# Cross-attention block, then an expert-choice mixture of experts over its rows

A Trainium2 kernel in raw Bass, and a series of changes to it. Each change is traced through the code, then its result is given.

The attention half runs 16 blocks of two 128-token tiles through `steps`, a software pipeline in which each engine works on different stages of neighbouring blocks. PE writes scores, transposes, outputs and gate products into the eight banks of `ps`, and ACT and DVE read them out. Batch 0's expert choice, a 15-round threshold search followed by masks, prefix sums and a one-hot lookup of column 0, is threaded through steps 10 to 16, with its prefix sums and that lookup in bank 0, and batch 1's runs inside the experts' first turns, with its prefix sums in bank 7. The experts half loops over 16 columns of 16 hidden chunks: PE multiplies up and down, ACT applies Gelu, DVE splits operands into high and low parts, and Pool gathers rows and adds scaled results into `out` by indirect DMA. Only counting semaphores order the engines, so every wait value has to match the increments made before it.

## The inputs

The reference program's inputs, by name, type and shape:

~~~text
x: float32 [2, 2048, 512]
ctx_768: float32 [2, 77, 384]
L0_xattn_Wq: float32 [512, 512]
L0_xattn_Wk: float32 [384, 512]
L0_xattn_Wv: float32 [384, 512]
L0_xattn_Wo: float32 [512, 512]
L0_xattn_bo: float32 [512]
L0_ffn_gate_w: float32 [8, 512]
L0_ffn_w1: float32 [8, 512, 2048]
L0_ffn_w2: float32 [8, 2048, 512]
~~~

## The kernel

This version passes the check below. Parts that the changes do not touch are left out, as marked.

~~~python
import concourse.bass as bass
from concourse import mybir
from concourse.alu_op_type import AluOpType as ALU
from contextlib import ExitStack
F32 = mybir.dt.float32
F32R = mybir.dt.float32r
BF16 = mybir.dt.bfloat16
U32 = mybir.dt.uint32
ACT = mybir.ActivationFunctionType
AX = mybir.AxisListType
P = 128
B, S, D = 2, 2048, 512
H, HD = 8, 64
J, CK = 77, 384
E, F = 8, 2048
CAP = 2 * S // E
KD, KC, KF = D // P, CK // P, F // P
HJ = H * J
HALF = HJ // 2
MAIN, REST = 6 * J, 2 * J
PAIR = 2 * J
CH = [(c * P, min(P, HJ - c * P)) for c in range(-(-HJ // P))]
NCH = len(CH)
WC = NCH * P
TPB = 2
NT = S // P
NBLK = B * NT // TPB
COLS = B * E
CT = CAP // P
EPS = 1e-5
CAND = 3
ROUNDS = 15
NV = 5
def xattn_expert_choice(nc, x, ctx, wq, wk, wv, wo, bo, gate_w, w1, w2, out):
    xn2_rows = nc.dram_tensor("xn2_rows", (B * S, D), F32, kind="Internal").ap()
# ... lines 36 to 40 left out
    with top:
        def sb(scope, name, shape, dt=F32):
            return scope.enter_context(nc.sbuf_tensor(name, shape, dt))
        def sem(name):
            return top.enter_context(nc.semaphore(name))
# ... lines 46 to 60 left out
        XB = sb(top, "XB", [P, 2, TPB, D])
        XN = sb(top, "XN", [P, TPB, D])
# ... lines 63 to 71 left out
        ps = top.enter_context(nc.psum_tensor("ps", [P, 8, 512], F32))
# ... lines 73 to 99 left out
        G, GF = 4, KF // 4
# ... lines 101 to 105 left out
        AH = sb(attn, "AH", [P, B, KD, HJ], F32R)
        AL = sb(attn, "AL", [P, B, KD, HJ], F32R)
        BH = sb(attn, "BH", [P, B, NCH, D], F32R)
        BL = sb(attn, "BL", [P, B, NCH, D], F32R)
# ... lines 110 to 123 left out
        CONSTS = 9
# ... lines 125 to 286 left out
        XR = sb(tiles, "XR", [P, 2, TPB, D])
        PR = sb(tiles, "PR", [P, TPB, H, J])
# ... lines 289 to 307 left out
        FIRST, LAST = -1, NBLK
        LOOP = (4, NBLK // B + 2)
        def steps(eng, body):
            for i in range(FIRST, LOOP[0]):
                body(i, i % 2, i // 2, lambda n: 0 <= n < NBLK)
            with eng.Fori(LOOP[0] // 2, LOOP[1] // 2, 1) as k:
                for u in range(2):
                    body(2 * k + u, u, k, lambda n: True)
            for i in range(LOOP[1], LAST + 1):
                body(i, i % 2, i // 2, lambda n: 0 <= n < NBLK)
# ... lines 318 to 321 left out
        TAIL = CH[-1][1]
# ... lines 323 to 329 left out
        SLOTS = 3
        GATED = NBLK // B + 2
        CHOICE = GATED + ROUNDS // SLOTS
        def at(i, n):
            return isinstance(i, int) and i == n
        def round_at(i, slot):
            if not isinstance(i, int):
                return None
            k = (i - GATED) * SLOTS + slot - (SLOTS - 1)
            return k if 0 <= k < ROUNDS else None
# ... lines 340 to 342 left out
        BANK = (0, 7)
# ... lines 344 to 366 left out
        def dve_round(dve, b, k):
            n = b * ROUNDS + k + 1
            if k == 0:
                dve.wait_ge(v_gate, (b + 1) * (NBLK // B))
                if b == 0:
                    nc.vector.memset(chain[:], 1.0)
                    link(nc.vector.memset(hit[:, 0, 0, 0:1], 0.0))
                    nc.vector.memset(chain[:, :, 0:1], 0.0)
                for m in range(CAND):
                    nc.vector.memset(bits[:, :, m:m + 1], 2.0 ** (32 * m - 95))
                nc.vector.memset(thr[:], 0.0).then_inc(s_init, 1)
                dve.wait_ge(s_init, b + 1)
            else:
                dve_narrow(dve, b, k - 1)
                dve.wait_ge(s_thr, n - 1)
                dve.wait_ge(s_bits, n - 1)
            nc.vector.tensor_tensor(u32(cand), each_cand(u32(thr)), u32(bits), ALU.bitwise_or).then_inc(s_cand, 1)
            dve.wait_ge(s_cand, n)
            shape = [P, E, CAND, NT]
            nc.vector.tensor_tensor(hit[:], probs[:, b].unsqueeze(2).broadcast_to(shape),
                                    cand[:].unsqueeze(3).broadcast_to(shape), ALU.is_ge).then_inc(s_hit, 1)
            nc.vector.tensor_scalar(u32(bits), u32(bits), 2, None, ALU.logical_shift_right).then_inc(s_bits, 1)
            dve.wait_ge(s_hit, n)
            with nc.allow_low_precision(reason="counts up to 16 are exact in bfloat16"):
                nc.vector.tensor_reduce(cnt[:], hit[:].rearrange("p e m t -> p (e m) t"), AX.X,
                                        ALU.add).then_inc(s_cnt, 1)
        def pe_round(pe, b, k):
            pe.wait_ge(s_cnt, b * ROUNDS + k + 1)
            nc.tensor.matmul(choice(round_bank(b, k))[2], ones_bf[:], cnt[:], start=True, stop=True).then_inc(s_tot, 1)
        def dve_masks(dve, b):
            dve_narrow(dve, b, ROUNDS - 1)
            dve.wait_ge(s_thr, (b + 1) * ROUNDS)
            nc.vector.tensor_tensor(tied[:], probs[:, b], spread(thr), ALU.is_equal)
            link(nc.vector.tensor_tensor(above[:], probs[:, b], spread(thr), ALU.is_gt))
            with nc.allow_low_precision(reason="counts up to 16 are exact in bfloat16"):
                nc.vector.tensor_reduce(cnt[:, 0:E], above[:], AX.X, ALU.add).then_inc(s_mask, 1)
        def pe_before(pe, b, m):
            pe.wait_ge(s_mask, 2 * b + m + 1)
            inside, sums, counts, _ = choice(BANK[b])
            if m == 0:
                nc.tensor.matmul(counts[:, 0:E], ones_bf[:], cnt[:, 0:E], start=True, stop=True)
            flat = (tied, chosen)[m][:].rearrange("p c t -> p (c t)")
            nc.tensor.matmul(inside, before_bf[:], flat, start=True, stop=True)
            nc.tensor.matmul(sums, ones_bf[:], flat, start=True, stop=True).then_inc(s_before, 1)
        def dve_places(dve, b, m):
            dve.wait_ge(s_before, 2 * b + m + 1)
            inside, sums, _, _ = choice(BANK[b])
            link(nc.vector.tensor_tensor_scan(run[:].rearrange("p c t -> p (c t)"),
                                              chain[:].rearrange("p c t -> p (c t)"), sums, 0.0, ALU.mult, ALU.add))
            link(nc.vector.tensor_tensor(run2[:], run[:], sums.rearrange("p (c t) -> p c t", t=NT), ALU.subtract))
            nc.vector.tensor_tensor(place[:], run2[:], inside.rearrange("p (c t) -> p c t", t=NT),
                                    ALU.add).then_inc(s_placed, 1)
            dve.wait_ge(s_placed, 2 * b + m + 1)
        def dve_chosen(dve, b):
            dve.wait_ge(s_before, 2 * b + 1)
            nc.vector.tensor_scalar(room[:], choice(BANK[b])[2][:, 0:E], -1.0, float(CAP), ALU.mult, ALU.add)
            dve_places(dve, b, 0)
            link(nc.vector.tensor_tensor(q1[:], place[:], spread(room), ALU.is_lt))
            link(nc.vector.tensor_tensor(q2[:], q1[:], tied[:], ALU.mult))
            nc.vector.tensor_tensor(chosen[:], q2[:], above[:], ALU.add).then_inc(s_mask, 1)
        def dve_gate_parts(b):
            prob = probs[:, b]
            link(nc.vector.tensor_copy(gp[0][:], prob))
            link(nc.vector.tensor_tensor(rest1[:], prob, gp[0][:], ALU.subtract))
            link(nc.vector.tensor_copy(gp[1][:], rest1[:]))
            link(nc.vector.tensor_tensor(rest2[:], rest1[:], gp[1][:], ALU.subtract))
            link(nc.vector.tensor_copy(gp[2][:], rest2[:]))
        def dve_rows(dve, b):
# ... lines 435 to 443 left out
            link(nc.vector.tensor_scalar(row[:, b], q2[:], -1.0, None, ALU.add))
        def dve_vals(b, e0, e1):
            n0, n1 = e0 * NT, e1 * NT
            shape = [P, n1 - n0, CT]
            def each(t):
                return t.unsqueeze(2).broadcast_to(shape)
            quarters = inq[:].rearrange("p c t q -> p (c t) q")[:, n0:n1, :]
            link(nc.vector.tensor_tensor(quarters, each(quarter[:].rearrange("p c t -> p (c t)")[:, n0:n1]),
                                         quarter_iota[:].unsqueeze(1).broadcast_to(shape), ALU.is_equal))
            numbers = [part_iota[:].broadcast_to([P, n1 - n0]), tile_iota[:, b].rearrange("p e t -> p (e t)")[:, n0:n1],
                       *(g[:].rearrange("p c t -> p (c t)")[:, n0:n1] for g in gp)]
            for v, number in enumerate(numbers):
                last = nc.vector.tensor_tensor(vals[:, b, e0:e1, :, v, :].rearrange("p c t q -> p (c t) q"),
                                               quarters, each(number), ALU.mult)
            last.then_inc(s_vals, 1)
        rows_flat = row[:].rearrange("p b c t -> p (b c t)")
        vals_flat = vals[:].rearrange("p b c t v q -> p (b c t v q)")
        flat_idx = tok_idx[:].rearrange("p c q -> p (c q)")
        flat_gate = tok_gate[:].rearrange("p c q -> p (c q)")
        def dve_one_hot(c):
            shape = [P, NT, P]
            nc.vector.tensor_tensor(hot[:], rows_flat[:, bass.ds(c * NT, NT)].unsqueeze(2).broadcast_to(shape),
                                    col_iota[:].unsqueeze(1).broadcast_to(shape), ALU.is_equal).then_inc(h_hot, 1)
        def pe_lookup(pe, c, bank):
            pe.wait_ge(h_hot, c + 1)
            for t in range(NT):
                last = nc.tensor.matmul(choice(bank)[3], hot[:, t, :],
                                        vals_flat[:, bass.ds(c * (NT * NV * CT) + t * NV * CT, NV * CT)],
                                        start=(t == 0), stop=(t == NT - 1))
            last.then_inc(h_used, 1)
        def dve_found(dve, c, bank):
            dve.wait_ge(h_used, c + 1)
            nc.vector.tensor_copy(found[:].rearrange("p v q -> p (v q)"), choice(bank)[3]).then_inc(h_found, 1)
            dve.wait_ge(h_found, c + 1)
            nc.vector.tensor_tensor(fsum[:], found[:, 2, :], found[:, 3, :], ALU.add).then_inc(h_fsum, 1)
            nc.vector.scalar_tensor_tensor(out=flat_idx[:, bass.ds(c * CT, CT)], in0=found[:, 1, :], scalar=float(P),
                                           in1=found[:, 0, :], op0=ALU.mult, op1=ALU.add)
            dve.wait_ge(h_fsum, c + 1)
            nc.vector.tensor_tensor(flat_gate[:, bass.ds(c * CT, CT)], fsum[:], found[:, 4, :],
                                    ALU.add).then_inc(h_idx, 1)
        f_raw = [sem(f"f_raw{i}") for i in range(2)]
        f_hh = sem("f_hh")
        f_passed = sem("f_passed")
        f_out = sem("f_out")
        (f_w1h, f_w2h, f_w1l, f_w2l, f_up, f_gelu, f_h, f_down, f_gidx, f_sidx, f_tr, f_eTh, f_eTl, f_ya, f_yd,
         f_yfree) = (sem(f"f_{n}") for n in
                     "w1h w2h w1l w2l up gelu h down gidx sidx tr eTh eTl ya yd yfree".split())
        f_rows = sem("f_rows")
        f_scat = sem("f_scat")
        w1_g = w1.rearrange("e (k p) f -> e p k f", p=P)
        w2_g = w2.rearrange("e (k p) d -> e p k d", p=P)
        def passed(eng, sem, value):
            eng.wait_ge(sem, value)
            eng.sem_inc(f_passed, 1)
        def sp_weights(sp, i, e, g, wait):
# ... lines 499 to 503 left out
        def sp_attention(sp):
            def step(i, u, half, has):
# ... lines 506 to 512 left out
                for kind, n in lanes:
# ... lines 514 to 525 left out
                    else:
                        to1, to2, done = out_blk[n], xn2_blk[n], sp.snap(n + 1)
                        sp.wait_ge(v_x1, done)
                        sp.dma_start(to1, X1[:, u]).then_inc(d_x1[u], 16)
                        sp.wait_ge(a_xn2, done)
                        sp.dma_start(to2, XN2[:, u]).then_inc(d_xn2[u], 16)
            def has_(has, n):
                return has(n) if isinstance(n, int) else True
            def early(i, n, k):
                return n >= k if isinstance(n, int) else True
            for i in range(-2, 4):
                if i == -1:
                    sp.wait_ge(p_fold, len(folds))
                step(i, i % 2, i // 2, lambda n: 0 <= n < NBLK)
            with sp.Fori(2, NBLK // 2 - 2, 1) as k:
# ... lines 541 to 548 left out
        def pool_rstd(pool, mv, ve, rs, nb, ready, mid, scaled, done, used, n):
            pool.wait_ge(ready, n + 1)
            if not isinstance(n, int) or n > 0:
                pool.wait_ge(used, n)
            pool.tensor_tensor(nb[:], mv[:, :, 0], minus_c[:], ALU.mult)
            pool.tensor_tensor(ve[:], mv[:, :, 1], eps_c[:], ALU.add).then_inc(mid, 1)
            pool.wait_ge(mid, n + 1)
            pool.tensor_tensor(rs[:], ve[:], pow_c[:], ALU.pow).then_inc(scaled, 1)
            pool.wait_ge(scaled, n + 1)
            pool.tensor_tensor(nb[:], nb[:], rs[:], ALU.mult).then_inc(done, 1)
        def pool_gather(pool, i, first):
            if not first:
                passed(pool, f_rows, i * CT * 16)
            pool.wait_ge(h_idx, i + 1)
            pool.tensor_copy(gidx[:], flat_idx[:, bass.ds(i * CT, CT)]).then_inc(f_gidx, 1)
            passed(pool, f_gidx, i + 1)
            if first:
                pool.wait_ge(a_xn, NBLK)
                for u in range(2):
                    pool.wait_ge(d_xn2[u], 16 * NBLK // B // 2)
            else:
                passed(pool, f_tr, i * KD)
            src = xn2_rows[0:S, :] if first else xn2_rows
            for c in range(CT):
                pool.indirect_dma_start(out=rows_in[:, c, :], out_offset=None, in_=src,
                                        in_offset=bass.IndirectOffsetOnAxis(ap=gidx[:, c:c + 1], axis=0),
                                        ).then_inc(f_rows, 16)
        def pool_attention(pool):
            def step(i, u, half, has):
# ... lines 578 to 588 left out
                if has(i):
                    for t in range(TPB):
                        pool.wait_ge(v_rec, 2 * i + t + 1)
                        over = srec[:, t * H:(t + 1) * H].unsqueeze(2).broadcast_to([P, H, J])
                        pool.tensor_tensor(PR[:, t], PR[:, t], over, ALU.mult).then_inc(g_prob, 1)
            steps(pool, step)
        def act_gate_exp(act, n):
            act.wait_ge(v_gsub, n + 1)
            nc.scalar.activation(gexp[:], gsub[:], ACT.Exp).then_inc(a_gexp, 1)
        def act_xn2T(act, n):
            act.wait_ge(p_xn2T, n + 1)
            nc.scalar.activation(xn2T[:], ps[:, 6:8, :], ACT.Copy).then_inc(a_xn2T, 1)
        def act_normalise(act, src, rs, nb, dst, ready, done, n):
            act.wait_ge(ready, n + 1)
            for t in range(TPB):
                last = nc.scalar.activation(dst[:, t, :], src[:, t, :], ACT.Identity, bias=nb[:, t:t + 1],
                                            scale=rs[:, t:t + 1])
            last.then_inc(done, 1)
        def act_xTh(act, n):
            act.wait_ge(p_xT, n + 1)
            nc.scalar.activation(xTh[:], ps[:, 6:8, :], ACT.Copy).then_inc(a_xTh, 1)
        def act_attention(act):
            def exp(i, t):
                act.wait_ge(v_nmax, 2 * i + t + 1)
                for h in range(H):
                    last = nc.scalar.activation(PR[:, t, h, :], tile_scores(t)[:, h // 4, h % 4, :], ACT.Exp,
                                                bias=nmax[:, t, h:h + 1], scale=HD ** -0.5,
                                                accum_out=ssum[:, t * H + h:t * H + h + 1])
                last.then_inc(a_exp, 1)
            def step(i, u, half, has):
                if has(i - 1):
                    act.wait_ge(p_pT, i)
                    nc.scalar.activation(pTh[0:TAIL, :, NCH - 1, :], tails, ACT.Copy).then_inc(a_tails, 1)
                    nc.scalar.activation(pTh[:, :, 0:NCH - 1, :],
                                         ps[:, 6:8, :].rearrange("p t (c q) -> p t c q", q=P),
                                         ACT.Copy).then_inc(a_pTh, 1)
                if has(i - 3):
                    act_gate_exp(act, i - 3)
# ... lines 627 to 630 left out
                if has(i - 2):
                    if not isinstance(i, int) or i >= 4:
                        act.wait_ge(d_xn2[u], 16 * half - 16)
                    act_normalise(act, X1[:, u], rs2, nb2, XN2[:, u], g_nb2, a_xn2, i - 2)
                if has(i):
                    exp(i, 1)
                if has(i + 2):
                    act_normalise(act, XB[:, u], rs1, nb1, XN, g_nb1, a_xn, i + 2)
                if has(i - 2):
                    act_xn2T(act, i - 2)
            steps(act, step)
        def stats(src, st, done):
            for t in range(TPB):
                last = nc.vector.bn_stats(st[:, t, :], src[:, t, :])
            last.then_inc(done, 1)
        def aggregate(st, mv, done):
            for t in range(TPB):
                last = nc.vector.bn_aggr(mv[:, t, :], st[:, t, :])
            last.then_inc(done, 1)
        def dve_gate_scores(dve, n, scores):
            dve.wait_ge(p_g, n + 1)
            nc.vector.tensor_reduce(gmax[:], scores, AX.X, ALU.max).then_inc(v_gmax, 1)
            dve.wait_ge(v_gmax, n + 1)
            nc.vector.tensor_tensor(gsub[:], scores, gmax[:].unsqueeze(2).broadcast_to([P, TPB, E]),
                                    ALU.subtract).then_inc(v_gsub, 1)
        def dve_gate(dve, n):
            dve.wait_ge(a_gexp, n + 1)
            nc.vector.tensor_reduce(gsum[:], gexp[:], AX.X, ALU.add).then_inc(v_gsum, 1)
            dve.wait_ge(v_gsum, n + 1)
            nc.vector.reciprocal(grec[:], gsum[:]).then_inc(v_grec, 1)
            dve.wait_ge(v_grec, n + 1)
            b, pair = n // (NBLK // B), n % (NBLK // B) if isinstance(n, int) else n & (NBLK // B - 1)
            flat = probs[:].rearrange("p b e t -> p (b e t)")
            for t in range(TPB):
                to = b * (E * NT) + pair * TPB + t
                last = nc.vector.tensor_scalar(flat[:, bass.ds(to, E, step=NT)], gexp[:, t, :],
                                               grec[:, t:t + 1], None, ALU.mult)
            last.then_inc(v_gate, 1)
        def dve_x1(dve, n, u, stored):
            dve.wait_ge(p_o, n + 1)
            dve.wait_ge(g_xr, n + 1)
            if stored is not None:
                dve.wait_ge(d_x1[u], stored)
            nc.vector.tensor_tensor(X1[:, u], ps[:, 4:6, :], XR[:, u], ALU.add).then_inc(v_x1, 1)
        def dve_xTl(dve, n):
            dve.wait_ge(a_xTh, n + 1)
            nc.vector.tensor_tensor(xTl[:], ps[:, 6:8, :], xTh[:].bitcast(F32), ALU.subtract).then_inc(v_xTl, 1)
        def dve_attention(dve):
            def maximum(i, t):
                dve.wait_ge(p_s, 2 * i + t + 1)
                nc.vector.tensor_reduce(smax[:, t, :].rearrange("p (s h) -> p s h", s=2), tile_scores(t),
                                        AX.X, ALU.max).then_inc(v_max, 1)
                dve.wait_ge(v_max, 2 * i + t + 1)
                nc.vector.tensor_scalar(nmax[:, t, :], smax[:, t, :], -HD ** -0.5, None,
                                        ALU.mult).then_inc(v_nmax, 1)
            def step(i, u, half, has):
                if round_at(i, 0) is not None:
                    dve_round(dve, 0, round_at(i, 0))
                if at(i, CHOICE + 1):
                    dve_chosen(dve, 0)
                    dve_places(dve, 0, 1)
                    dve_rows(dve, 0)
                    dve_vals(0, 0, 1)
                    dve_one_hot(0)
                if has(i - 1):
                    dve.wait_ge(a_tails, i)
                    nc.vector.tensor_tensor(pTl[0:TAIL, :, NCH - 1, :], tails,
                                            pTh[0:TAIL, :, NCH - 1, :].bitcast(F32),
                                            ALU.subtract).then_inc(v_tails, 1)
                    dve.wait_ge(a_pTh, i)
                    nc.vector.tensor_tensor(pTl[:, :, 0:NCH - 1, :],
                                            ps[:, 6:8, :].rearrange("p t (c q) -> p t c q", q=P),
                                            pTh[:, :, 0:NCH - 1, :].bitcast(F32), ALU.subtract).then_inc(v_pTl, 1)
                if round_at(i, 1) is not None:
                    dve_round(dve, 0, round_at(i, 1))
                if at(i, CHOICE + 1):
                    dve_found(dve, 0, BANK[0])
                if has(i - 3):
                    dve_gate_scores(dve, i - 3, gate_sc)
                if has(i - 2):
                    dve_x1(dve, i - 2, u, 16 * half - 16 if not isinstance(i, int) or i >= 4 else None)
                if has(i):
                    maximum(i, 0)
                if has(i - 2):
                    dve.wait_ge(v_x1, i - 1)
                    stats(X1[:, u], st2, v_st2)
                if has(i + 2):
                    dve.wait_ge(d_x[u], 16 * half + 32)
# ... lines 719 to 723 left out
                elif has(i - 2):
                    dve.wait_ge(v_st2, i - 1)
                if has(i - 2):
                    aggregate(st2, mv2, v_mv2)
                if has(i + 2):
                    dve.wait_ge(v_st1, i + 3)
                if has(i):
                    maximum(i, 1)
                if has(i + 2):
                    aggregate(st1, mv1, v_mv1)
                if has(i - 3):
                    dve_gate(dve, i - 3)
                if transposed(i, has):
                    dve_xTl(dve, i + 1)
                if has(i):
                    for t in range(TPB):
                        dve.wait_ge(a_exp, 2 * i + t + 1)
                        nc.vector.reciprocal(srec[:, t * H:(t + 1) * H],
                                             ssum[:, t * H:(t + 1) * H]).then_inc(v_rec, 1)
                if round_at(i, 2) is not None:
                    dve_round(dve, 0, round_at(i, 2))
                if at(i, GATED + 1):
                    dve_gate_parts(0)
                if at(i, CHOICE):
                    dve_masks(dve, 0)
            steps(dve, step)
            dve_x1(dve, NBLK - 1, (NBLK - 1) % 2, 16 * (NBLK // 2 - 1))
            dve.wait_ge(v_x1, NBLK)
            stats(X1[:, (NBLK - 1) % 2], st2, v_st2)
            dve.wait_ge(g_nb2, NBLK - 1)
            dve.wait_ge(v_st2, NBLK)
            aggregate(st2, mv2, v_mv2)
        def pe_xT():
# ... lines 757 to 760 left out
            last.then_inc(p_xT, 1)
        def pe_gate(scores):
            for t in range(TPB):
                for dk in range(KD):
                    last = nc.tensor.matmul(scores[:, t, :], xn2T[:, t, dk * P:(dk + 1) * P], gwT[:, dk, :],
                                            start=(dk == 0), stop=(dk == KD - 1))
            last.then_inc(p_g, 1)
        def pe_xn2T(u):
            for t in range(TPB):
                for dk in range(KD):
                    last = nc.tensor.transpose(ps[:, 6 + t, dk * P:(dk + 1) * P],
                                               XN2[:, u, t, dk * P:(dk + 1) * P], ident[:])
            last.then_inc(p_xn2T, 1)
        def pe_attention(pe):
            def three(psum, pairs, **kw):
# ... lines 776 to 780 left out
                return last
            def second_norm(i, u, has):
                pe.wait_ge(a_xn2, i - 1)
                if has(i + 1):
                    pe.wait_ge(v_xTl, i + 2)
                pe_xn2T(u)
            def step(i, u, half, has):
                if round_at(i - 1, 2) is not None:
                    pe_round(pe, 0, round_at(i - 1, 2))
                if at(i, CHOICE + 1):
                    pe_before(pe, 0, 0)
                if has(i - 1):
                    pe.wait_ge(g_prob, 2 * i - 1)
                    if has(i - 3):
                        pe.wait_ge(a_xn2T, i - 2)
                    elif has(i):
                        pe.wait_ge(v_xTl, i + 1)
# ... lines 798 to 804 left out
                    last.then_inc(p_pT, 1)
                if has(i - 3):
                    pe.wait_ge(a_xn2T, i - 2)
                    pe_gate(gate_sc)
                if round_at(i, 0) is not None:
                    pe_round(pe, 0, round_at(i, 0))
                if at(i, CHOICE + 1):
                    pe_before(pe, 0, 1)
                    pe.wait_ge(s_vals, 1)
                    pe_lookup(pe, 0, BANK[0])
                if at(i, 0):
                    pe.wait_ge(e_lo, len(folds))
                if has(i):
                    pe.wait_ge(v_xTl, i + 1)
                    if isinstance(i, int):
                        batch = i // (NBLK // B)
# ... lines 821 to 825 left out
                    for t in range(TPB):
                        for part in range(2):
                            if has(i - 1) and (t, part) == (0, 1):
                                pe.wait_ge(v_tails, i)
                            if has(i - 3) and (t, part) == (1, 1):
                                pe.wait_ge(v_gsub, i - 2)
                            if round_at(i, 1) is not None and (t, part) == (1, 1):
                                pe_round(pe, 0, round_at(i, 1))
                            last = three(ps[:, 2 * t + part, 0:HALF],
                                         [(xTh[:, t, dk * P:(dk + 1) * P], xTl[:, t, dk * P:(dk + 1) * P],
                                           fh[:, bass.ds(base[dk] + part * HALF, HALF)],
                                           fl[:, bass.ds(base[dk] + part * HALF, HALF)])
                                          for dk in range(KD)])
                        last.then_inc(p_s, 1)
                if transposed(i, has):
                    pe.wait_ge(a_xn, i + 2)
# ... lines 842 to 844 left out
                if has(i - 1):
# ... lines 846 to 857 left out
                        last = three(ps[:, 4 + t, :],
                                     [(pTh[0:k, t, c, :], pTl[0:k, t, c, :],
                                       fh[0:k, bass.ds(base[c], D)], fl[0:k, bass.ds(base[c], D)])
                                      for c, (_, k) in enumerate(CH)])
                        if t == 0 and has(i - 2) and not at(i, NBLK):
                            second_norm(i, u, has)
                    last.then_inc(p_o, 1)
                elif has(i - 2):
                    second_norm(i, u, has)
                if at(i, CHOICE + 1):
                    second_norm(i, u, has)
            steps(pe, step)
        tiles.close()
        attn.close()
        ffn = ExitStack()
        SLOTS1, SLOTS2 = 4, 8
# ... lines 874 to 882 left out
        Y = sb(ffn, "Y", [P, CT, D])
        flat_eTh = eTh[:].rearrange("p b k n -> p (b k n)")
        flat_eTl = eTl[:].rearrange("p b k n -> p (b k n)")
        EB = KD * CAP
        def columns(eng, body):
            body(0, True)
            body(1, True)
            with eng.Fori(2, COLS - 1, 1) as i:
                body(i, True)
            body(COLS - 1, False)
        ROUNDS_AT = range(2, 2 + ROUNDS)
        CHOICE_AT = ROUNDS_AT[-1] + 1
        LOOKUP = 3
        TURNS = tuple(range(KF // 2, KF, 2))
        def sp_experts(sp):
            for g in range(2, G):
                sp_weights(sp, 0, 0, g, True)
            with sp.Fori(1, COLS, 1) as i:
                for g in range(G):
                    sp_weights(sp, i, i & (E - 1), g, True)
        def pool_experts(pool):
            def body(i, more):
                if more:
                    pool_gather(pool, i + 1, False)
                pool.tensor_copy(sidx[:], flat_idx[:, bass.ds(i * CT, CT)]).then_inc(f_sidx, 1)
                passed(pool, f_sidx, i + 1)
                for c in range(CT):
                    if c < CT // 2:
                        passed(pool, f_yd, i * (CT // 2) + c + 1)
                    else:
                        passed(pool, f_ya, i * (CT // 2) + c - CT // 2 + 1)
                    pool.indirect_dma_start(out=out_rows,
                                            out_offset=bass.IndirectOffsetOnAxis(ap=sidx[:, c:c + 1], axis=0),
                                            in_=Y[:, c, :], in_offset=None, compute_op=ALU.add,
                                            ).then_inc(f_scat, 16)
                passed(pool, f_scat, (i + 1) * CT * 16)
                pool.sem_inc(f_yfree, 1)
            pool_rstd(pool, mv2, ve2, rs2, nb2, v_mv2, g_ve2, g_rs2, g_nb2, a_xn2, NBLK - 1)
            for u in range(2):
                pool.wait_ge(d_xn2[u], 16 * NBLK // 2)
                pool.wait_ge(d_x1[u], 16 * NBLK // 2)
            columns(pool, body)
        def act_experts(act):
            def weights(i, f, wait1, wait2):
                g, j = divmod(f, GF)
                if j == 0:
                    act.wait_ge(f_raw[g % 2], 64 * i + 32 * (g // 2 + 1))
                if wait1 is not None:
                    act.wait_ge(f_up, wait1)
                nc.scalar.activation(w1h[:, f % SLOTS1], w1_raw[:, g % 2, :, j * P:(j + 1) * P],
                                     ACT.Copy).then_inc(f_w1h, 1)
                if wait2 is not None:
                    act.wait_ge(f_down, wait2)
                nc.scalar.activation(w2h[:, f % SLOTS2], w2_raw[:, g % 2, j, :], ACT.Copy).then_inc(f_w2h, 1)
            def token_chunk(i, k, bank):
                act.wait_ge(f_tr, i * KD + k + 1)
                half = (i & 1) * EB
                nc.scalar.activation(flat_eTh[:, bass.ds(half + k * CAP, CAP)], ps[:, bank, :],
                                     ACT.Copy).then_inc(f_eTh, 1)
            def body(i, more):
                for f in range(KF):
                    if f + 2 < KF:
                        weights(i, f + 2, i * KF + f - 1 if f >= 2 else None,
                                i * KF + f - 5 if f >= 6 else None)
                    elif more:
                        weights(i + 1, f + 2 - KF, i * KF + f - 1, i * KF + f - 5)
                    act.wait_ge(f_up, i * KF + f + 1)
                    if f >= 2:
                        act.wait_ge(f_h, i * KF + f - 1)
                    nc.scalar.activation(hf[:, f % 2, :], ps[:, 4 + f % 2, :], ACT.Gelu).then_inc(f_gelu, 1)
                    if at(i, 0) and f == 0:
                        act_gate_exp(act, NBLK - 2)
                        act_xn2T(act, NBLK - 1)
                    if at(i, 0) and f == 2:
                        act_gate_exp(act, NBLK - 1)
                    if more and f - 1 in TURNS:
                        token_chunk(i + 1, TURNS.index(f - 1), 6)
                act.wait_ge(f_yfree, i + 1)
                for c in range(CT // 2, CT):
                    if c < CT - 1:
                        act.wait_ge(f_out, i * (CT - 1) + c + 1)
                    else:
                        act.wait_ge(f_down, (i + 1) * KF)
                    nc.scalar.activation(Y[:, c, :], ps[:, c, :], ACT.Copy,
                                         scale=flat_gate[:, bass.ds(i * CT + c, 1)]).then_inc(f_ya, 1)
            act.wait_ge(p_o, NBLK)
            for f in range(2):
                weights(0, f, None, None)
            u = (NBLK - 1) % 2
            act.wait_ge(d_xn2[u], 16 * (NBLK // 2 - 1))
            act_normalise(act, X1[:, u], rs2, nb2, XN2[:, u], g_nb2, a_xn2, NBLK - 1)
            for k in range(KD):
                token_chunk(0, k, k)
            columns(act, body)
        def dve_experts(dve):
            def weights(f, n):
                g, j = divmod(f, GF)
                dve.wait_ge(f_w1h, n + 1)
                nc.vector.tensor_tensor(w1l[:, f % SLOTS1], w1_raw[:, g % 2, :, j * P:(j + 1) * P],
                                        w1h[:, f % SLOTS1].bitcast(F32), ALU.subtract).then_inc(f_w1l, 1)
                dve.wait_ge(f_w2h, n + 1)
                nc.vector.tensor_tensor(w2l[:, f % SLOTS2], w2_raw[:, g % 2, j, :],
                                        w2h[:, f % SLOTS2].bitcast(F32), ALU.subtract).then_inc(f_w2l, 1)
            def token_chunk(i, k, bank):
                dve.wait_ge(f_eTh, i * KD + k + 1)
                at = bass.ds((i & 1) * EB + k * CAP, CAP)
                nc.vector.tensor_tensor(flat_eTl[:, at], ps[:, bank, :], flat_eTh[:, at].bitcast(F32),
                                        ALU.subtract).then_inc(f_eTl, 1)
            def body(i, more):
                for f in range(KF):
                    if f + 2 < KF or more:
                        weights((f + 2) % KF, i * KF + f + 2)
                    dve.wait_ge(f_gelu, i * KF + f + 1)
                    if f >= 4:
                        dve.wait_ge(f_down, i * KF + f - 3)
                    nc.vector.tensor_copy(hh[:, f % 4], hf[:, f % 2, :]).then_inc(f_hh, 1)
                    dve.wait_ge(f_hh, i * KF + f + 1)
                    nc.vector.tensor_tensor(hl[:, f % 4], hf[:, f % 2, :], hh[:, f % 4].bitcast(F32),
                                            ALU.subtract).then_inc(f_h, 1)
                    if more and f == LOOKUP - 2:
                        dve_one_hot(i + 1)
                    if more and f == LOOKUP:
                        dve_found(dve, i + 1, BANK[1])
                    if at(i, 0) and f == 0:
                        dve_gate(dve, NBLK - 2)
                        dve_vals(0, 1, E)
                    if at(i, 0) and f == 1:
                        dve_gate_scores(dve, NBLK - 1, gate_sc7)
                    if at(i, 0) and f == 2:
                        dve_gate(dve, NBLK - 1)
                    q = i * KF + f if isinstance(i, int) else None
                    if q in ROUNDS_AT:
                        dve_round(dve, 1, q - ROUNDS_AT[0])
                    if q == CHOICE_AT:
                        dve_masks(dve, 1)
                    if q == CHOICE_AT + 2:
                        dve_chosen(dve, 1)
                    if q == CHOICE_AT + 4:
                        dve_places(dve, 1, 1)
                        dve_rows(dve, 1)
                    if q == CHOICE_AT + 5:
                        dve_gate_parts(1)
                    if q == CHOICE_AT + 6:
                        dve_vals(1, 0, E)
                    if more and f - 1 in TURNS:
                        token_chunk(i + 1, TURNS.index(f - 1), 6)
                dve.wait_ge(f_yfree, i + 1)
                for c in range(CT // 2):
                    dve.wait_ge(f_out, i * (CT - 1) + c + 1)
                    nc.vector.tensor_scalar(Y[:, c, :], ps[:, c, :], flat_gate[:, bass.ds(i * CT + c, 1)],
                                            None, ALU.mult).then_inc(f_yd, 1)
            dve.sem_inc(f_yfree, 1)
            for f in range(2):
                weights(f, f)
            dve_gate_scores(dve, NBLK - 2, gate_sc7)
            for k in range(KD):
                token_chunk(0, k, k)
            columns(dve, body)
        def pe_experts(pe):
            def transposes(i, k, bank):
                if k == 0:
                    pe.wait_ge(f_rows, 16 * CT * (i + 1))
                if bank == 6:
                    pe.wait_ge(f_eTl, i * KD + k)
                for c in range(CT):
                    last = nc.tensor.transpose(ps[:, bank, c * P:(c + 1) * P],
                                               rows_in[:, c, k * P:(k + 1) * P], ident[:])
                last.then_inc(f_tr, 1)
            def up(i, f):
                pe.wait_ge(f_w1l, i * KF + f + 1)
                if f == 0:
                    pe.wait_ge(f_eTl, (i + 1) * KD)
                if at(i, 0) and f == 0:
                    pe.wait_ge(v_x1, NBLK)
                if f >= 2:
                    pe.wait_ge(f_gelu, i * KF + f - 1)
                for k in range(KD):
                    chunk = bass.ds(halves[0] + k * CAP, CAP)
# ... lines 1061 to 1066 left out
            def down(i, f):
                pe.wait_ge(f_h, i * KF + f + 1)
                pe.wait_ge(f_w2l, i * KF + f + 1)
                for c in range(CT):
                    th, tl = (t[:, f % 4, c * P:(c + 1) * P] for t in (hh, hl))
                    wh, wl = w2h[:, f % SLOTS2, :], w2l[:, f % SLOTS2, :]
                    nc.tensor.matmul(ps[:, c, :], th, wh, start=(f == 0), stop=False)
                    nc.tensor.matmul(ps[:, c, :], th, wl, start=False, stop=False)
                    last = nc.tensor.matmul(ps[:, c, :], tl, wh, start=False, stop=(f == KF - 1))
                    if f == KF - 1 and c < CT - 1:
                        last.then_inc(f_out, 1)
                last.then_inc(f_down, 1)
            halves = [0]
            def body(i, more):
                halves[0] = (i & 1) * EB if isinstance(i, int) else pe.snap((i & 1) * EB)
                for f in range(KF):
                    up(i, f)
                    q = i * KF + f if isinstance(i, int) else None
                    if at(i, 0) and f == 0:
                        pe.wait_ge(a_xn2, NBLK)
                        pe.wait_ge(v_gsub, NBLK - 1)
                        pe_xn2T((NBLK - 1) % 2)
                    if at(i, 0) and f == 1:
                        pe.wait_ge(a_xn2T, NBLK)
                        pe_gate(gate_sc7)
                    if q is not None and q - 1 in ROUNDS_AT:
                        pe_round(pe, 1, q - 1 - ROUNDS_AT[0])
                    if more and f == LOOKUP:
                        pe_lookup(pe, i + 1, BANK[1])
                    if q == CHOICE_AT + 1:
                        pe_before(pe, 1, 0)
                    if q == CHOICE_AT + 3:
                        pe_before(pe, 1, 1)
                    if f >= 2:
                        down(i, f - 2)
                    if more and f in TURNS:
                        transposes(i + 1, TURNS.index(f), 6)
                for f in range(KF - 2, KF):
                    down(i, f)
            pe.wait_ge(a_xn2T, NBLK - 1)
            pe_gate(gate_sc7)
            pe.wait_ge(v_gsub, NBLK - 2)
            for k in range(KD):
                transposes(0, k, k)
            columns(pe, body)
        with nc.Block() as block:
            @block.sync
            def _(sp):
                sp_setup(sp)
                sp_attention(sp)
                sp_experts(sp)
# ... lines 1118 to 1138 left out
_INS = ['x', 'ctx_768', 'L0_xattn_Wq', 'L0_xattn_Wk', 'L0_xattn_Wv', 'L0_xattn_Wo', 'L0_xattn_bo', 'L0_ffn_gate_w',
        'L0_ffn_w1', 'L0_ffn_w2']
def kernel(**inputs):
# ... lines 1142 to 1147 left out
    for name in _INS:
        a = _np.ascontiguousarray(inputs[name])
        arrays[f"in_{name}_dram"] = a
        args.append(nc.dram_tensor(f"in_{name}_dram", a.shape, _mybir.dt.from_np(a.dtype), kind="ExternalInput").ap())
    out = nc.dram_tensor("out_dram", (B, S, D), _mybir.dt.float32, kind="ExternalOutput").ap()
# ... lines 1153 to 1156 left out
~~~

## The check

Each version is built for the chip and then run in the instruction-level simulator with its race detector on. The run must end, and the outputs must be finite and agree with the reference within bounds. A version can fail by a data race (a PSUM bank conflict among them), a semaphore race, a deadlock, NaN or inf, wrong values, a read of memory that it has not written, or a refusal by the build. The simulator fills memory that was never written with NaN and refuses most reads of bytes that still belong to an earlier tile.

## Change 1, to the kernel above

~~~diff
--- before.py
+++ after.py
@@ -906,11 +906,9 @@
                     pool_gather(pool, i + 1, False)
                 pool.tensor_copy(sidx[:], flat_idx[:, bass.ds(i * CT, CT)]).then_inc(f_sidx, 1)
                 passed(pool, f_sidx, i + 1)
+                passed(pool, f_ya, i + 1)
+                passed(pool, f_yd, i + 1)
                 for c in range(CT):
-                    if c < CT // 2:
-                        passed(pool, f_yd, i * (CT // 2) + c + 1)
-                    else:
-                        passed(pool, f_ya, i * (CT // 2) + c - CT // 2 + 1)
                     pool.indirect_dma_start(out=out_rows,
                                             out_offset=bass.IndirectOffsetOnAxis(ap=sidx[:, c:c + 1], axis=0),
                                             in_=Y[:, c, :], in_offset=None, compute_op=ALU.add,
~~~

The change replaces the Pool engine's per-chunk waits on f_yd and f_ya before each scatter of Y with one wait on each semaphore, at i + 1, ahead of the scatter loop. Two things are to be checked: whether f_ya and f_yd at i + 1 imply that every Y[:, c, :] of column i is written, and whether f_yfree is raised only after all of column i's scatters have landed.

In each column DVE writes Y[:, 0, :] and Y[:, 1, :], and ACT writes Y[:, 2, :] and Y[:, 3, :]. Each of these four instructions carries its own `.then_inc(f_yd, 1)` or `.then_inc(f_ya, 1)`. Both semaphores therefore gain CT // 2 = 2 per column, and column i is complete at 2 * (i + 1).

Pool now waits for i + 1. In column 0, f_yd >= 1 proves only chunk 0. f_ya >= 1 follows f_out >= 3, so PE has finished chunk 1's sum, but that says nothing of DVE's second `tensor_scalar`. The scatter with c = 1 is issued and reads Y[:, 1, :] with no order against the DVE write of it. From column 1 on, earlier columns alone supply 2 * i >= i + 1, so the waits show nothing of column i.

For f_yfree, `passed(pool, f_scat, (i + 1) * CT * 16)` still precedes `pool.sem_inc(f_yfree, 1)`. Four scatters of 16 make 64 per column, so Y is released only after all have landed. That place holds, but the scatter's read of Y races with DVE's write.

Verdict: it fails with a data race.

Result: the version failed with a data race.

~~~text
RaceCondition: Single-core race (core 0)
READ(Y) without proper synchronization with prior op WRITE(Y) which is DVE instruction #760, but this READ is only synchronized with DVE instructions through #759. The current op is SDMA packets on SWDGE queue 0 (qPoolDynamic) engines 0,1,2,3,4,5,6,7,8,9,10,11,12,13,14,15 (#9 on engine 0).
Prior Instruction I-3182 : DVE TensorScalarPtr wait:S[f_out]>=2 out=[dt.float32@Y_set+512:[[2048, 128], [1, 512]]] in=[dt.float32@ps_set+512:[[4096, 128], [1, 512]], dt.float32@tok_gate_set+1:[[64, 128], [1, 1]]] op0=AluOpType.mult reverse0=False op1=AluOpType.bypass reverse1=False apply_transpose=False is_tensor_scalar_addr=False is_scalar_tensor_tensor=False is_tensor_tensor_scan=False negate_second_output=False  update:S[f_yd]++1
[cut]
~~~

## Change 2, to the kernel above

~~~diff
--- before.py
+++ after.py
@@ -484,7 +484,6 @@
         f_raw = [sem(f"f_raw{i}") for i in range(2)]
         f_hh = sem("f_hh")
         f_passed = sem("f_passed")
-        f_out = sem("f_out")
         (f_w1h, f_w2h, f_w1l, f_w2l, f_up, f_gelu, f_h, f_down, f_gidx, f_sidx, f_tr, f_eTh, f_eTl, f_ya, f_yd,
          f_yfree) = (sem(f"f_{n}") for n in
                      "w1h w2h w1l w2l up gelu h down gidx sidx tr eTh eTl ya yd yfree".split())
@@ -906,16 +905,14 @@
                     pool_gather(pool, i + 1, False)
                 pool.tensor_copy(sidx[:], flat_idx[:, bass.ds(i * CT, CT)]).then_inc(f_sidx, 1)
                 passed(pool, f_sidx, i + 1)
+                passed(pool, f_ya, i + 1)
+                passed(pool, f_yd, i + 1)
                 for c in range(CT):
-                    if c < CT // 2:
-                        passed(pool, f_yd, i * (CT // 2) + c + 1)
-                    else:
-                        passed(pool, f_ya, i * (CT // 2) + c - CT // 2 + 1)
                     pool.indirect_dma_start(out=out_rows,
                                             out_offset=bass.IndirectOffsetOnAxis(ap=sidx[:, c:c + 1], axis=0),
                                             in_=Y[:, c, :], in_offset=None, compute_op=ALU.add,
                                             ).then_inc(f_scat, 16)
-                passed(pool, f_scat, (i + 1) * CT * 16)
+                    passed(pool, f_scat, (i * CT + c + 1) * 16)
                 pool.sem_inc(f_yfree, 1)
             pool_rstd(pool, mv2, ve2, rs2, nb2, v_mv2, g_ve2, g_rs2, g_nb2, a_xn2, NBLK - 1)
             for u in range(2):
@@ -957,14 +954,12 @@
                         act_gate_exp(act, NBLK - 1)
                     if more and f - 1 in TURNS:
                         token_chunk(i + 1, TURNS.index(f - 1), 6)
+                act.wait_ge(f_down, (i + 1) * KF)
                 act.wait_ge(f_yfree, i + 1)
                 for c in range(CT // 2, CT):
-                    if c < CT - 1:
-                        act.wait_ge(f_out, i * (CT - 1) + c + 1)
-                    else:
-                        act.wait_ge(f_down, (i + 1) * KF)
-                    nc.scalar.activation(Y[:, c, :], ps[:, c, :], ACT.Copy,
-                                         scale=flat_gate[:, bass.ds(i * CT + c, 1)]).then_inc(f_ya, 1)
+                    last = nc.scalar.activation(Y[:, c, :], ps[:, c, :], ACT.Copy,
+                                                scale=flat_gate[:, bass.ds(i * CT + c, 1)])
+                last.then_inc(f_ya, 1)
             act.wait_ge(p_o, NBLK)
             for f in range(2):
                 weights(0, f, None, None)
@@ -1026,11 +1021,12 @@
                         dve_vals(1, 0, E)
                     if more and f - 1 in TURNS:
                         token_chunk(i + 1, TURNS.index(f - 1), 6)
+                dve.wait_ge(f_down, (i + 1) * KF)
                 dve.wait_ge(f_yfree, i + 1)
                 for c in range(CT // 2):
-                    dve.wait_ge(f_out, i * (CT - 1) + c + 1)
-                    nc.vector.tensor_scalar(Y[:, c, :], ps[:, c, :], flat_gate[:, bass.ds(i * CT + c, 1)],
-                                            None, ALU.mult).then_inc(f_yd, 1)
+                    last = nc.vector.tensor_scalar(Y[:, c, :], ps[:, c, :], flat_gate[:, bass.ds(i * CT + c, 1)],
+                                                   None, ALU.mult)
+                last.then_inc(f_yd, 1)
             dve.sem_inc(f_yfree, 1)
             for f in range(2):
                 weights(f, f)
@@ -1073,8 +1069,6 @@
                     nc.tensor.matmul(ps[:, c, :], th, wh, start=(f == 0), stop=False)
                     nc.tensor.matmul(ps[:, c, :], th, wl, start=False, stop=False)
                     last = nc.tensor.matmul(ps[:, c, :], tl, wh, start=False, stop=(f == KF - 1))
-                    if f == KF - 1 and c < CT - 1:
-                        last.then_inc(f_out, 1)
                 last.then_inc(f_down, 1)
             halves = [0]
             def body(i, more):
~~~

The change drops f_out, makes ACT and DVE wait for f_down and signal f_ya and f_yd once per column, and has Pool wait after every scatter. Two things are to be checked: whether one increment on the last write covers every Y[:, c, :] that Pool scatters, and whether the next column's down matmuls write ps[:, c, :] only after ACT and DVE have read it.

ACT writes Y[:, 2, :] and Y[:, 3, :], DVE writes Y[:, 0, :] and Y[:, 1, :], and `last.then_inc` sits on the second write of each pair. f_ya and f_yd thus gain 1 per column and reach i + 1 in column i, the value Pool waits for ahead of its loop. The Trainium skill's page "PSUM — Partial Sum Buffer" states that ScalarE and VectorE queues are strict FIFO and that an increment on an engine instruction fires at its completion. The increment on the second write therefore also covers the first, and all four chunks are written before any scatter. The f_scat waits climb by 16 to (i + 1) * 64 before f_yfree rises.

Both engines read banks 0 to 3 after f_down >= (i + 1) * 16, the last matmul of chunk 3. The next writer is down(i + 1, 0), which waits for f_h >= (i + 1) * 16 + 1. DVE raises that count behind its own two reads, and only after f_gelu >= (i + 1) * 16 + 1, which ACT raises behind its two reads. No bank is rewritten before it is read.

Verdict: it passes the check.

Result: the version passed the check.

## Change 3, to the kernel above

~~~diff
--- before.py
+++ after.py
@@ -687,11 +687,8 @@
                 if round_at(i, 0) is not None:
                     dve_round(dve, 0, round_at(i, 0))
                 if at(i, CHOICE + 1):
-                    dve_chosen(dve, 0)
                     dve_places(dve, 0, 1)
                     dve_rows(dve, 0)
-                    dve_vals(0, 0, 1)
-                    dve_one_hot(0)
                 if has(i - 1):
                     dve.wait_ge(a_tails, i)
                     nc.vector.tensor_tensor(pTl[0:TAIL, :, NCH - 1, :], tails,
@@ -703,12 +700,15 @@
                                             pTh[:, :, 0:NCH - 1, :].bitcast(F32), ALU.subtract).then_inc(v_pTl, 1)
                 if round_at(i, 1) is not None:
                     dve_round(dve, 0, round_at(i, 1))
-                if at(i, CHOICE + 1):
-                    dve_found(dve, 0, BANK[0])
-                if has(i - 3):
+                if has(i - 3) and not at(i, CHOICE + 1):
                     dve_gate_scores(dve, i - 3, gate_sc)
                 if has(i - 2):
                     dve_x1(dve, i - 2, u, 16 * half - 16 if not isinstance(i, int) or i >= 4 else None)
+                if at(i, CHOICE + 1):
+                    dve_vals(0, 0, 1)
+                    dve_one_hot(0)
+                    dve_found(dve, 0, BANK[0])
+                    dve_gate_scores(dve, i - 3, gate_sc)
                 if has(i):
                     maximum(i, 0)
                 if has(i - 2):
@@ -727,6 +727,9 @@
                     aggregate(st2, mv2, v_mv2)
                 if has(i + 2):
                     dve.wait_ge(v_st1, i + 3)
+                if at(i, CHOICE):
+                    dve.wait_ge(p_s, 2 * i + 2)
+                    dve_masks(dve, 0)
                 if has(i):
                     maximum(i, 1)
                 if has(i + 2):
@@ -745,7 +748,7 @@
                 if at(i, GATED + 1):
                     dve_gate_parts(0)
                 if at(i, CHOICE):
-                    dve_masks(dve, 0)
+                    dve_chosen(dve, 0)
             steps(dve, step)
             dve_x1(dve, NBLK - 1, (NBLK - 1) % 2, 16 * (NBLK // 2 - 1))
             dve.wait_ge(v_x1, NBLK)
@@ -788,7 +791,7 @@
                 if round_at(i - 1, 2) is not None:
                     pe_round(pe, 0, round_at(i - 1, 2))
                 if at(i, CHOICE + 1):
-                    pe_before(pe, 0, 0)
+                    pe_before(pe, 0, 1)
                 if has(i - 1):
                     pe.wait_ge(g_prob, 2 * i - 1)
                     if has(i - 3):
@@ -808,10 +811,6 @@
                     pe_gate(gate_sc)
                 if round_at(i, 0) is not None:
                     pe_round(pe, 0, round_at(i, 0))
-                if at(i, CHOICE + 1):
-                    pe_before(pe, 0, 1)
-                    pe.wait_ge(s_vals, 1)
-                    pe_lookup(pe, 0, BANK[0])
                 if at(i, 0):
                     pe.wait_ge(e_lo, len(folds))
                 if has(i):
@@ -861,6 +860,12 @@
                                       for c, (_, k) in enumerate(CH)])
                         if t == 0 and has(i - 2) and not at(i, NBLK):
                             second_norm(i, u, has)
+                        if t == 0 and at(i, CHOICE):
+                            pe.wait_ge(a_exp, 2 * i + 1)
+                            pe_before(pe, 0, 0)
+                        if t == 0 and at(i, CHOICE + 1):
+                            pe.wait_ge(s_vals, 1)
+                            pe_lookup(pe, 0, BANK[0])
                     last.then_inc(p_o, 1)
                 elif has(i - 2):
                     second_norm(i, u, has)
@@ -968,11 +973,11 @@
             act.wait_ge(p_o, NBLK)
             for f in range(2):
                 weights(0, f, None, None)
+            for k in range(KD):
+                token_chunk(0, k, k)
             u = (NBLK - 1) % 2
             act.wait_ge(d_xn2[u], 16 * (NBLK // 2 - 1))
             act_normalise(act, X1[:, u], rs2, nb2, XN2[:, u], g_nb2, a_xn2, NBLK - 1)
-            for k in range(KD):
-                token_chunk(0, k, k)
             columns(act, body)
         def dve_experts(dve):
             def weights(f, n):
@@ -1034,9 +1039,9 @@
             dve.sem_inc(f_yfree, 1)
             for f in range(2):
                 weights(f, f)
-            dve_gate_scores(dve, NBLK - 2, gate_sc7)
             for k in range(KD):
                 token_chunk(0, k, k)
+            dve_gate_scores(dve, NBLK - 2, gate_sc7)
             columns(dve, body)
         def pe_experts(pe):
             def transposes(i, k, bank):
@@ -1103,11 +1108,11 @@
                         transposes(i + 1, TURNS.index(f), 6)
                 for f in range(KF - 2, KF):
                     down(i, f)
-            pe.wait_ge(a_xn2T, NBLK - 1)
-            pe_gate(gate_sc7)
             pe.wait_ge(v_gsub, NBLK - 2)
             for k in range(KD):
                 transposes(0, k, k)
+            pe.wait_ge(a_xn2T, NBLK - 1)
+            pe_gate(gate_sc7)
             columns(pe, body)
         with nc.Block() as block:
             @block.sync
~~~

The change moves batch 0's masks, choice and lookup to other points of steps CHOICE and CHOICE + 1 and reorders the experts' prologue around the gate of block NBLK - 2. Two things are to be checked: whether bank 0 has no other pending reader or writer when pe_before and pe_lookup write it, and whether PE's waits on s_mask and s_vals close no cycle with DVE.

The first half of block 15's tile 0 scores goes into bank 0 in step 15. PE waits a_exp >= 31 before pe_before(pe, 0, 0), and exp(15, 0) itself waits for v_nmax 31, which follows DVE's maximum, so both readers are done. From there the turns alternate: s_before 1, dve_chosen reads, s_mask 2, pe_before(pe, 0, 1), s_before 2, dve_places reads, s_vals 1, pe_lookup, h_used 1, dve_found. transposes(0, 0, 0) writes bank 0 after v_gsub >= 14, which DVE raises behind dve_found. Bank 0 is free at each of these writes.

For the waits, dve_masks needs p_s 32, which PE raises in step 15 before the output loop where it waits for s_mask 1. dve_chosen ends DVE's step 15 and needs only that loop's s_before from PE. PE opens step 16 with s_mask 2 already on its way. s_vals follows dve_x1 of block 14, which needs p_o 15 from PE's step 15. In the prologue PE transposes before its gate, and ACT and DVE take the token chunks before act_normalise and dve_gate_scores, so the order runs one way and no circle closes.

Verdict: it passes the check.

Result: the version passed the check.

## Change 4, on top of change 2

~~~diff
--- before.py
+++ after.py
@@ -807,10 +807,6 @@
                     pe_gate(gate_sc)
                 if round_at(i, 0) is not None:
                     pe_round(pe, 0, round_at(i, 0))
-                if at(i, CHOICE + 1):
-                    pe_before(pe, 0, 1)
-                    pe.wait_ge(s_vals, 1)
-                    pe_lookup(pe, 0, BANK[0])
                 if at(i, 0):
                     pe.wait_ge(e_lo, len(folds))
                 if has(i):
@@ -860,10 +856,14 @@
                                       for c, (_, k) in enumerate(CH)])
                         if t == 0 and has(i - 2) and not at(i, NBLK):
                             second_norm(i, u, has)
+                        if t == 0 and at(i, CHOICE):
+                            pe.wait_ge(a_exp, 2 * i + 1)
+                            pe_before(pe, 0, 0)
+                        if t == 0 and at(i, CHOICE + 1):
+                            pe.wait_ge(s_vals, 1)
+                            pe_lookup(pe, 0, BANK[0])
                     last.then_inc(p_o, 1)
                 elif has(i - 2):
-                    second_norm(i, u, has)
-                if at(i, CHOICE + 1):
                     second_norm(i, u, has)
             steps(pe, step)
         tiles.close()
@@ -889,9 +889,10 @@
             with eng.Fori(2, COLS - 1, 1) as i:
                 body(i, True)
             body(COLS - 1, False)
-        ROUNDS_AT = range(2, 2 + ROUNDS)
+        LOOKUP = 3
+        ROUNDS_AT = tuple(q for q in range(3, 5 + KF) if not KF <= q < KF + LOOKUP)[:ROUNDS]
         CHOICE_AT = ROUNDS_AT[-1] + 1
-        LOOKUP = 3
+        assert len(ROUNDS_AT) == ROUNDS
         TURNS = tuple(range(KF // 2, KF, 2))
         def sp_experts(sp):
             for g in range(2, G):
~~~

The change moves PE's lookup, adds a pe_before(pe, 0, 0) in step CHOICE, removes pe_before(pe, 0, 1) and one second_norm call, and spaces ROUNDS_AT around the lookup. Two things are to be checked: whether p_xn2T reaches the count that act_xn2T waits for at block NBLK - 2, and whether each s_before count and each round index matches the mask and round DVE expects.

Steps 2 to 15 call second_norm once each, so p_xn2T reaches 14. In step 16 `not at(i, NBLK)` bars the loop's call, and the removed call was the only other. act_xn2T(act, 14) waits for 15, while PE's next pe_xn2T stands behind `pe.wait_ge(a_xn2T, NBLK - 1)`. That circle would stop ACT and PE.

For rounds, ROUNDS_AT is 3 to 15, 19 and 20, but `q - ROUNDS_AT[0]` turns the last two into 16 and 17. dve_round(dve, 1, 16) would wait for s_tot >= 31 when 15 + 13 = 28 have been raised.

Both faults lie later than s_before. PE's new pe_before(pe, 0, 0) in step 15 raises s_before to 1. Step 16 still opens with pe_before(pe, 0, 0). Its wait for s_mask >= 1 is already met, so PE writes `counts`, `inside` and `sums` in bank 0 a second time. DVE's dve_chosen opens its step 16 on s_before >= 1, given by the first call, and reads `counts` into `room`. Nothing orders that read against the second call's matmuls, so the version has a data race in bank 0.

Verdict: it fails with a data race.

Result: the version failed with a data race.

~~~text
PsumBankConflict: PSUM bank conflict (core 0): DVE READ(ps) and the earlier PE WRITE(ps) both use PSUM bank 0, partitions 0-31, and nothing orders them: the earlier instruction is PE instruction #1831 and engine DVE is only synchronized with PE instructions through #1813. Two engines may not access one 2048-byte PSUM bank within the same 32-partition quadrant at the same time, reads included and whether or not their bytes overlap (here partitions 0-127 on PE and 0-127 on DVE): the bank is one single-ported RAM per partition and the hardware does not arbitrate. On trn2 the NEFF runs to completion and NRT reports TRAINIUM_NC_ERROR_TYPE_PSUM_COLLISION (NRT_EXEC_COMPLETED_WITH_ERR, code 1004), a colliding read can return corrupted data and a colliding Activation or DVE write is mostly dropped; measured for every pairing of a PE write, an Activation read or write and a DVE read or write in one block, clean across quadrants and across banks. Order the two with a semaphore wait, or put them on different banks. (neuron-cc's scheduler fences such pairs, in a pass concourse does not run; Tile serializes the accesses to each PSUM bank.)
[cut]
~~~
